# A change to a kernel

A Trainium2 kernel in raw Bass. Each change is traced through the code before it is run; then its result is given, and at the end why.

## The inputs

From the reference program:

~~~python
kernel_name = 'mk_lm_tower_d1_tok_ids768_r4_5d4cfe'
~~~

The reference program's inputs, by name, type and shape:

~~~text
x: int32 [16, 128]
mask_BS_i1_0: int32 [16, 128]
pos_BS: int32 [16, 128]
L0_tok_word_emb: float32 [30522, 192]
L0_tok_pos_emb: float32 [128, 192]
L0_tok_type_emb: float32 [2, 192]
L0_tok_gamma: float32 [192]
L0_tok_beta: float32 [192]
L0_attn_in_proj_weight: float32 [576, 192]
L0_attn_in_proj_bias: float32 [576]
L0_attn_logit_scale: float32 [12, 1, 1]
L0_attn_head_scale: float32 [12, 1, 1]
L0_attn_out_w: float32 [192, 192]
L0_attn_out_b: float32 [192]
L0_ffn_Wqk: float32 [192, 384]
L0_ffn_bqk: float32 [384]
L0_ffn_Wv: float32 [3, 192, 64]
L0_ffn_bv: float32 [3, 64]
L0_ffn_conv_w: float32 [64, 1, 3]
L0_ffn_conv_b: float32 [64]
L0_ffn_glob: float32 [4, 64]
L0_ffn_pos_bias: float32 [64, 64]
L0_ffn_Wg1: float32 [192, 32]
L0_ffn_bg1: float32 [32]
L0_ffn_Wg2: float32 [32, 3]
L0_ffn_bg2: float32 [3]
L0_ffn_Wp: float32 [192, 192]
L0_ffn_bp: float32 [192]
~~~

## The kernel

This version passes the check below. Parts that the changes do not touch are left out, as marked.

~~~python
from contextlib import ExitStack
import concourse.bass as bass
from concourse import mybir
ALU = mybir.AluOpType
ACT = mybir.ActivationFunctionType
AX = mybir.AxisListType
F32 = mybir.dt.float32
F32R = mybir.dt.float32r
F16 = mybir.dt.float16
BF16 = mybir.dt.bfloat16
I32 = mybir.dt.int32
U32 = mybir.dt.uint32
P = 128
LOG_SCALE_MAX = 4.605170185988092
MASK_Q, MASK_K = 128.0, 64.0
KEY_SCALE = 16.0
CAUSAL_OFF = -1.0e30
def block_kernel(nc, word_ids, type_ids, pos_ids, word_emb, pos_emb, type_emb, gamma, beta,
# ... lines 19 to 21 left out
    C = word_emb.shape[1]
    T = word_ids.shape[1]
    H = logit_scale.shape[0]
    D = C // H
    L = out.shape[0]
    NPOS = P // L
# ... lines 28 to 31 left out
    NG = 3
    J = H // 2
# ... lines 34 to 38 left out
    with ctx:
        def sb(name, shape, dt=F32):
            return ctx.enter_context(nc.sbuf_tensor(name, shape, dt))
        def pb(name, shape, dt=F32):
            return ctx.enter_context(nc.psum_tensor(name, shape, dt))
        def sem(name):
            return ctx.enter_context(nc.semaphore(name))
        def two(name, shape, dt=F32):
            return [sb(f"{name}{i}", shape, dt) for i in range(2)]
        ids_w = sb("ids_w", [P, T], I32)
        ids_t = sb("ids_t", [P, T], I32)
        type_f = sb("type_f", [P, T])
        pos_row_i = sb("pos_row_i", [P, T * P], I32)
        pos_row = sb("pos_row", [P, T * P])
        iota_p = sb("iota_p", [P, 1])
        pos_tab = sb("pos_tab", [P, C])
# ... lines 55 to 60 stand in the diff
        ident_h = sb("ident_h", [P, P], F16)
        ident_b = sb("ident_b", [P, P], BF16)
        minus_half = sb("minus_half", [P, 2 * H])
        eps = sb("eps", [P, 3])
        own_pos = sb("own_pos", [P, NPOS], F16)
# ... lines 66 to 71 left out
        w2_f = sb("w2_f", [P, 2, NW2])
        w2_hi = sb("w2_hi", [P, 2, NW2], F32R)
        w2_lo = sb("w2_lo", [P, 2, NW2], F32R)
        wo_f = sb("wo_f", [P, 2, C])
        wo_s = sb("wo_s", [P, 2, C])
        hs_col = sb("hs_col", [P, 2])
        wp_f = sb("wp_f", [P, 2, C])
        mm_own = sb("mm_own", [P, 2, P], F16)
        mm_sum = sb("mm_sum", [P, P], F16)
        mm_sel = sb("mm_sel", [P, J, P], F16)
        mm_lhs = sb("mm_lhs", [P, J, P], F16)
        causal = sb("causal", [P, 4, P], BF16)
        conv_c = sb("conv_c", [HD, 4])
        wg2_b = sb("wg2_b", [P, E, G1])
# ... lines 86 to 92 stand in the diff
        mv1 = two("mv1", [P, 2])
        ve1 = two("ve1", [P, 1])
        rs1 = two("rs1", [P, 1])
        nrm = two("nrm", [P, C])
        nrg = two("nrg", [P, C])
        st2 = two("st2", [P, 6])
        mv2 = two("mv2", [P, 2])
        ve2 = two("ve2", [P, 1])
        rs2 = two("rs2", [P, 1])
# ... lines 102 to 109 left out
        unit = two("unit", [P, 2 * C])
        qks = two("qks", [P, 2 * H, 4 * D], F16)
# ... lines 112 to 117 stand in the diff
        oa = two("oa", [P, 2 * P])
        ot = two("ot", [P, 2, P])
        h1t = two("h1t", [P, C])
        psA = pb("psA", [P, 512])
        psB = pb("psB", [P, 512])
        psC = pb("psC", [P, 512])
# ... lines 124 to 129 stand in the diff
        s_win = sem("w_in_loaded")
        s_w2 = sem("w2_loaded")
        s_wop = sem("w_out_loaded")
        s_misc = sem("misc_loaded")
# ... lines 134 to 140 stand in the diff
        s_ln1 = sem("rstd1_done")
# ... lines 142 to 148 stand in the diff
        s_qkv = sem("qkv_done")
        s_sq = sem("squares_done")
        s_ss = sem("square_sums")
        s_rn = sem("rnorm_done")
        s_unit = sem("unit_done")
# ... lines 154 to 159 stand in the diff
        s_mx = sem("max_done")
        s_mT = sem("max_transposed")
        s_nmt = sem("max_copied")
        s_st = sem("scores_t_done")
        s_ex = sem("exp_done")
        s_pv = sem("pv_done")
        s_rc = sem("recip_done")
        s_oa = sem("attn_out_done")
        s_oT = sem("attn_transposed")
        s_ot = sem("attn_t_copied")
        s_pr = sem("proj_done")
        s_h1 = sem("h1_done")
# ... lines 172 to 243 left out
        pX = psA
# ... lines 245 to 247 left out
        pP = [psC, psD]
        block = ctx.enter_context(nc.Block())
# ... lines 250 to 262 stand in the diff
            for s in range(hi, n + last):
                one(s)
        qk3 = psC[:, 0:2 * C].rearrange("p (h d) -> p h d", d=D)
        trb = psB[:, 256:512].bitcast(F16)
        mtb = psA[:, 256:320].bitcast(F16)
        pvo = psD[:, 256:256 + H * DA].rearrange("p (h d) -> p h d", d=DA)
        @block.sync
        def _(sp):
            sp.dma_start(ids_w[:], word_ids).then_inc(s_ids, 16)
            sp.dma_start(pos_row_i[:], pos_ids.partition_broadcast(P)).then_inc(s_tabs, 16)
            sp.dma_start(pos_tab[:], pos_emb).then_inc(s_tabs, 16)
            sp.dma_start(type_tab[:].rearrange("p a c -> p (a c)"),
                         type_emb.rearrange("a c -> (a c)").partition_broadcast(P)).then_inc(s_tabs, 16)
            sp.dma_start(ids_t[:], type_ids).then_inc(s_tabs, 16)
            sp.dma_start(wi_f[:, 0, :], w_in[0:P, :]).then_inc(s_win, 16)
            sp.wait_ge(s_zero, 1)
            sp.dma_start(wi_f[0:CB, 1, :], w_in[P:C, :]).then_inc(s_win, 16)
            sp.dma_start(wi_f[CB:CB + 1, 1, :], b_in.unsqueeze(0)).then_inc(s_win, 16)
            sp.wait_ge(s_zero, 3)
            sp.dma_start(wo_f[:, 0, :], w_out[0:P, :]).then_inc(s_wop, 16)
            sp.dma_start(wo_f[0:CB, 1, :], w_out[P:C, :]).then_inc(s_wop, 16)
            sp.dma_start(wo_f[CB:CB + 1, 1, :], b_out.unsqueeze(0)).then_inc(s_wop, 16)
            hs16 = head_scale.rearrange("h a b -> h (a b)")
            sp.dma_start(hs_col[:, 0:1], hs16[0:P // D, :].unsqueeze(1).broadcast_to([P // D, D, 1])).then_inc(s_wop, 16)
            sp.dma_start(hs_col[0:CB, 1:2], hs16[P // D:H, :].unsqueeze(1).broadcast_to([H - P // D, D, 1])).then_inc(s_wop, 16)
            sp.dma_start(wp_f[:, 0, :], w_p[0:P, :]).then_inc(s_wop, 16)
            sp.dma_start(wp_f[0:CB, 1, :], w_p[P:C, :]).then_inc(s_wop, 16)
            sp.dma_start(wp_f[CB:CB + 1, 1, :], b_p.unsqueeze(0)).then_inc(s_wop, 16)
            def store_h1(t, b):
# ... lines 292 to 300 stand in the diff
            for i in range(4):
                sp.dma_start(hb[:, 4 * i:4 * i + 4, :], src[:, 4 * i:4 * i + 4, :]).then_inc(q_h[i], 16)
            def store_out(u, b):
                wait(sp, q_o, u + 1)
                sp.dma_start(out[bass.ts(u, 2), :, :].rearrange("l n c -> n l c"), p_o[b][:]).then_inc(s_out[b], 16)
# ... lines 306 to 308 left out
            steps(sp, stages2, U, 1)
            for b in range(2):
                sp.wait_ge(s_out[b], 16 * (U // 2))
        @block.gpsimd
# ... lines 313 to 344 stand in the diff
                                       own_pos[:].unsqueeze(1).broadcast_to([P, H, NPOS]), f, None, ALU.mult).then_inc(s_pc, 1)
                pool.memset(qks[b][:, 0:H, 3 * D + NPOS:3 * D + NPOS + 1], -MASK_Q).then_inc(s_pc, 1)
                pool.memset(qks[b][:, H:2 * H, 3 * D + NPOS:3 * D + NPOS + 1], MASK_K).then_inc(s_pc, 1)
                for p in range(2):
# ... lines 349 to 389 stand in the diff
            def rnorm(t, b):
                wait(pool, s_ss, 2 * t + 2)
                pool.tensor_tensor(rno[b][:], ssc[b][:], minus_half[:], ALU.pow).then_inc(s_rn, 1)
                wait(pool, s_rn, 2 * t + 1)
                wait(pool, s_unit, t - 1)
                pool.tensor_tensor(rnk[b][:], rno[b][:], qk_scale[:], ALU.mult).then_inc(s_rn, 1)
            def unit_lo(t, b):
                wait(pool, s_uh, 2 * t + 2)
                u = unit[b][:].rearrange("p (h d) -> p h d", d=D)
                pool.tensor_tensor(qks[b][:, 0:H, D:2 * D], u[:, 0:H, :], qks[b][:, 0:H, 0:D], ALU.subtract).then_inc(s_ul, 1)
                pool.tensor_tensor(qks[b][:, H:2 * H, 2 * D:3 * D], u[:, H:2 * H, :], qks[b][:, H:2 * H, 0:D], ALU.subtract).then_inc(s_ul, 1)
# ... lines 401 to 416 stand in the diff
                                   wg2_b[:].unsqueeze(1).broadcast_to([P, 2, E, G1]), ALU.mult).then_inc(q_gp, 1)
            def rstd2(u, b):
                wait(pool, q_st, 4 * u + 4)
                pool.tensor_tensor(p_ve[b][:], p_mv[b][:, :, 1:2].rearrange("p a o -> p (a o)"), eps[:, 0:2], ALU.add).then_inc(q_rs, 1)
                wait(pool, q_rs, 2 * u + 1)
                pool.tensor_tensor(p_rs[b][:], p_ve[b][:], minus_half[:, 0:2], ALU.pow).then_inc(q_rs, 1)
# ... lines 423 to 426 left out
            steps(pool, stages2, U, 1)
        @block.scalar
        def _(act):
# ... lines 430 to 433 left out
            act.dma_start(conv_c[:, 3:4], conv_b.unsqueeze(1)).then_inc(s_misc, 16)
            act.dma_start(wg2_b[:].rearrange("p e g -> p (e g)"), w_g2.rearrange("e g -> (e g)").partition_broadcast(P)).then_inc(s_misc, 16)
            act.dma_start(bg2_b[:], b_g2.partition_broadcast(P)).then_inc(s_misc, 16)
            act.wait_ge(s_zero, 2)
            for dst, src in ((slice(0, 2 * C), w_qk), (slice(3 * C, NW2), w_g1)):
                act.dma_start(w2_f[:, 0, dst], src[0:P, :]).then_inc(s_w2, 16)
                act.dma_start(w2_f[0:CB, 1, dst], src[P:C, :]).then_inc(s_w2, 16)
            for e in range(E):
                dst = slice(2 * C + e * HD, 2 * C + (e + 1) * HD)
                act.dma_start(w2_f[:, 0, dst], w_v[e, 0:P, :]).then_inc(s_w2, 16)
                act.dma_start(w2_f[0:CB, 1, dst], w_v[e, P:C, :]).then_inc(s_w2, 16)
            act.dma_start(w2_f[CB:CB + 1, 1, 0:2 * C], b_qk.unsqueeze(0)).then_inc(s_w2, 16)
            act.dma_start(w2_f[CB:CB + 1, 1, 2 * C:3 * C], b_v.rearrange("e d -> (e d)").unsqueeze(0)).then_inc(s_w2, 16)
            act.dma_start(w2_f[CB:CB + 1, 1, 3 * C:NW2], b_g1.unsqueeze(0)).then_inc(s_w2, 16)
            act.wait_ge(s_tabs, 64)
            act.activation(pos_row[:], pos_row_i[:], ACT.Copy).then_inc(s_cs, 1)
            act.wait_ge(s_cd, 1)
# ... lines 451 to 458 stand in the diff
                act.activation(xt_hi[b][:].rearrange("p a n -> p (a n)"), psB[:, 0:2 * P], ACT.Copy).then_inc(s_hi, 1)
            def squares(t, b):
# ... lines 461 to 474 stand in the diff
            def copy_qkt(t, b, g):
                wait(act, s_tr, 3 * t + g + 1)
                wait(act, s_st, 3 * (t - 2) + g + 1)
                act.activation(qkt[b][:, g, :, :].rearrange("p a n -> p (a n)"), trb, ACT.Copy).then_inc(s_qkt, 1)
            def copy_max(t, b):
                wait(act, s_mT, t + 1)
                wait(act, s_st, 3 * (t - 1))
                act.activation(nmt[b][:], mtb, ACT.Copy).then_inc(s_nmt, 1)
            def exps(t, b, g):
                wait(act, s_st, 3 * t + g + 1)
                wait(act, s_pv, 3 * (t - 2) + g + 1)
                act.activation(et[b][:, 2 * g:2 * g + 2, :, :].rearrange("q j p c -> q p j c"),
                               psT[:, :, 0:2 * P].rearrange("q p (j c) -> q p j c", j=2),
                               ACT.Exp, scale=1.0 / KEY_SCALE).then_inc(s_ex, 1)
            def copy_ot(t, b):
                wait(act, s_oT, t + 1)
# ... lines 491 to 515 stand in the diff
                act.activation(p_xh[b][:].rearrange("p a n -> p (a n)"), pX[:], ACT.Copy).then_inc(q_hi, 1)
            def p_qkcopy(u, b):
                wait(act, q_qk, u + 1)
                wait(act, q_sc, u - 1)
                act.activation(p_qk[b][:, 0:2, :], pQ[:, 0, :].rearrange("p (a n) -> p a n", a=2), ACT.Copy).then_inc(q_qe, 1)
                act.activation(p_qk[b][0:HD, 2, :], pQ[0:HD, 1, 0:2 * P], ACT.Copy).then_inc(q_qe, 1)
                act.activation(p_qk[b][0:HD, 3, :], pQ[HD:P, 1, 0:2 * P], ACT.Copy).then_inc(q_qe, 1)
# ... lines 523 to 536 left out
            def p_ptcopy(u, b):
                wait(act, q_pT, u + 1)
                wait(act, q_pv, u - 1)
                for i in range(2):
                    act.activation(p_pt[b][:, 3 * i:3 * i + 3, :].rearrange("p a n -> p (a n)"), pP[i][:, 0:3 * P], ACT.Copy).then_inc(q_pt, 1)
            def p_ytcopy(u, b):
                wait(act, q_yT, u + 1)
                wait(act, q_pr, u - 1)
                act.activation(p_yt[b][:].rearrange("p a n -> p (a n)"), pX[:], ACT.Copy).then_inc(q_yt, 1)
# ... lines 546 to 556 left out
                    p_ytcopy(s - 1, 1 - b)
# ... lines 558 to 563 stand in the diff
            dve.memset(w2_f[:, 1, :], 0.0).then_inc(s_zero, 1)
# ... lines 565 to 570 stand in the diff
            dve.wait_ge(s_tabs, 64)
# ... lines 572 to 577 stand in the diff
                    dve.memset(tile[:, C + 1:2 * P], 0.0)
# ... lines 579 to 581 left out
                dve.memset(vaug[b][:, :, D:DA], 1.0)
# ... lines 583 to 624 stand in the diff
                                  ALU.subtract, ALU.mult).then_inc(s_xn, 1)
            def x_lo(t, b):
                wait(dve, s_hi, t + 1)
                dve.tensor_tensor(xt_lo[b][:].rearrange("p a n -> p (a n)"), psB[:, 0:2 * P],
                                  xt_hi[b][:].bitcast(F32).rearrange("p a n -> p (a n)"), ALU.subtract).then_inc(s_lo, 1)
            def square_sums(t, b):
                wait(dve, s_sq, t + 1)
                dve.tensor_reduce(ssq[b][:], sq[b][:].rearrange("p (h d) -> p h d", d=D), AX.X, ALU.add).then_inc(s_ss, 1)
                wait(dve, s_ss, 2 * t + 1)
                dve.tensor_scalar(ssc[b][:], ssq[b][:], 1e-24, None, ALU.max).then_inc(s_ss, 1)
            def units(t, b):
                wait(dve, s_rn, 2 * t + 2)
# ... lines 637 to 645 stand in the diff
            def attn_out(t, b):
                wait(dve, s_pv, 3 * t + 3)
                dve.reciprocal(rsum[b][:].unsqueeze(2), pvo[:, :, D:DA]).then_inc(s_rc, 1)
                wait(dve, s_rc, t + 1)
                wait(dve, s_oT, t - 1)
                dve.tensor_tensor(oa[b][:, 0:C].rearrange("p (h d) -> p h d", d=D), pvo[:, :, 0:D],
                                  rsum[b][:].unsqueeze(2).broadcast_to([P, H, D]), ALU.mult).then_inc(s_oa, 1)
            def residual(t, b):
                wait(dve, s_pr, t + 1)
# ... lines 655 to 693 stand in the diff
                for a in range(2):
                    dve.bn_stats(p_st[b][:, a, :], hb[:, bass.ds(2 * u + a, 1), :].rearrange("p a c -> p (a c)")).then_inc(q_st, 1)
            def p_stats_end(u, b):
                for a in range(2):
                    if isinstance(u, int):
                        wait(dve, q_st, 4 * u + 1 + a)
                    dve.bn_aggr(p_mv[b][:, a, :], p_st[b][:, a, :]).then_inc(q_st, 1)
            def p_norm(u, b):
                wait(dve, q_rs, 2 * u + 2)
                wait(dve, q_xT, u - 1)
                for a in range(2):
                    dve.tensor_scalar(p_xn[b][:, a, 0:C], hb[:, bass.ds(2 * u + a, 1), :].rearrange("p a c -> p (a c)"), p_mv[b][:, a, 0:1],
                                      p_rs[b][:, a:a + 1], ALU.subtract, ALU.mult).then_inc(q_xn, 1)
            def p_lo(u, b):
                wait(dve, q_hi, u + 1)
                dve.tensor_tensor(p_xl[b][:].rearrange("p a n -> p (a n)"), pX[:],
                                  p_xh[b][:].bitcast(F32).rearrange("p a n -> p (a n)"), ALU.subtract).then_inc(q_lo, 1)
# ... lines 711 to 816 left out
                dve.wait_ge(q_h[i], 16)
# ... lines 818 to 833 stand in the diff
            def qkv(t, b):
                wait(pe, s_lo, t + 1)
# ... lines 836 to 843 stand in the diff
                        first, last = k + c == 0, k == 2 and c == 1
                        pe.matmul(psC[:, 0:2 * C], x[:, c, :], w[:, c, 0:2 * C], start=first, stop=last)
                        m = pe.matmul(psD[:, 0:C], x[:, c, :], w[:, c, 2 * C:3 * C], start=first, stop=last)
                m.then_inc(s_qkv, 1)
            def transposes(t, b, g):
                wait(pe, s_ul, 2 * t + 2)
# ... lines 850 to 855 stand in the diff
                m.then_inc(s_tr, 1)
            def scores(t, b, g):
                wait(pe, s_qkt, 3 * t + g + 1)
                wait(pe, s_mx, 3 * t + g)
                for j in range(2):
                    for p in range(2):
                        r = slice(64 * p, 64 * p + 64)
                        m = pe.matmul(psS[:, p, j * P:(j + 1) * P], qkt[b][r, g, j, :], qkt[b][r, g, 2 + j, :], start=True, stop=True)
                m.then_inc(s_sc, 1)
# ... lines 865 to 875 stand in the diff
                        rs = slice(64 * p, 64 * p + 3 * D)
                        o = psT[:, p, j * P:(j + 1) * P]
                        pe.matmul(o, mm_lhs[r, 2 * g + j, :], nmt[b][r, :], start=True, stop=False)
                        m = pe.matmul(o, qkt[b][rs, g, 2 + j, :], qkt[b][rs, g, j, :], start=False, stop=True)
                m.then_inc(s_st, 1)
# ... lines 881 to 887 stand in the diff
                        m = pe.matmul(pvo[:, h, :], et[b][:, 2 * g + j, p, :], vaug[b][:, h, :], start=True, stop=True)
                m.then_inc(s_pv, 1)
            def out_transpose(t, b):
                wait(pe, s_oa, t + 1)
                for c in range(2):
                    m = pe.transpose(psB[:, c * P:(c + 1) * P], oa[b][:, c * P:(c + 1) * P], ident[:])
                m.then_inc(s_oT, 1)
            def project(t, b):
                wait(pe, s_ot, t + 1)
                for c in range(2):
# ... lines 898 to 939 stand in the diff
                        o = 256 * c + P * a
                        m = pe.transpose(pX[:, o:o + P], p_xn[b][:, a, c * P:(c + 1) * P], ident[:])
                m.then_inc(q_xT, 1)
            def p_qkv(u, b):
# ... lines 944 to 946 left out
                parts = [(p_xh[b], w2_hi), (p_xh[b], w2_lo), (p_xl[b], w2_hi)]
# ... lines 948 to 1059 left out
~~~

## The check

Each version is built for the chip and then run in the instruction-level simulator with its race detector on. The run must end, and the outputs must be finite and agree with the reference within bounds. A version can fail by a data race, a semaphore race, a deadlock, NaN or inf, wrong values, a read of memory that it has not written, or a refusal by the build. The simulator fills memory that was never written with NaN and refuses most reads of bytes that still belong to an earlier tile.

## Change 1, to the kernel above

~~~diff
--- before.py
+++ after.py
@@ -55,6 +55,8 @@
         type_tab = sb("type_tab", [P, 2, C])
         type_diff = sb("type_diff", [P, C])
         pos_tab0 = sb("pos_tab0", [P, C])
+        pos_parts = sb("pos_parts", [P, 3, C], BF16)
+        pos_rest = sb("pos_rest", [P, 1, C])
         gamma_b = sb("gamma_b", [P, C])
         beta_b = sb("beta_b", [P, C])
         ident = sb("ident", [P, P])
@@ -86,7 +88,7 @@
         bg2_b = sb("bg2_b", [P, E])
         word = sb("word", [P, T, C])
         h0 = sb("h0", [P, T, C])
-        onehot = two("onehot", [P, P])
+        onehot = two("onehot", [P, P], BF16)
         emb_a = two("emb_a", [P, C])
         emb_b = two("emb_b", [P, C])
         st1 = two("st1", [P, 6])
@@ -112,6 +114,7 @@
         qkt = two("qkt", [P, NG, 4, P], F16)
         nmx = two("nmx", [P, P], F16)
         nmt = two("nmt", [P, P], F16)
+        vnew = two("vnew", [P, C])
         vaug = two("vaug", [P, H, DA])
         et = two("et", [P, J, 2, P])
         rsum = two("rsum", [P, H])
@@ -124,6 +127,8 @@
         psD = pb("psD", [P, 512])
         psS = pb("psS", [P, 2, 512])
         psT = pb("psT", [P, 2, 512])
+        LAST = 4
+        LO = LAST + 2
         s_ids = sem("ids_loaded")
         s_tabs = sem("tables_loaded")
         s_zero = sem("weights_zeroed")
@@ -134,7 +139,7 @@
         s_pc = sem("pool_constants")
         s_cs = sem("setup_act")
         s_cd = sem("setup_dve")
-        s_word = [sem(f"word_rows_{i}") for i in range(4)]
+        s_word = [sem(f"word_rows_{i}") for i in range(LO + 1)]
         s_oh = sem("onehot_built")
         s_pos = sem("pos_rows_out")
         s_e1 = sem("embed_dve")
@@ -142,7 +147,8 @@
         s_aff = sem("affine_done")
         s_ln2 = sem("rstd2_done")
         s_xn = sem("xn_done")
-        s_nd = sem("norm_dve")
+        s_nd = sem("stats2_dve")
+        s_nrm = sem("embedding_normalised")
         s_xT = sem("x_transposed")
         s_hi = sem("x_hi_copied")
         s_lo = sem("x_lo_made")
@@ -154,6 +160,7 @@
         s_uh = sem("unit_hi")
         s_ul = sem("unit_lo")
         s_v = sem("v_copied")
+        s_va = sem("v_augmented")
         s_tr = sem("qk_transposed")
         s_qkt = sem("qkt_copied")
         s_sc = sem("scores_done")
@@ -250,13 +257,15 @@
         def wait(eng, s, value):
             if not isinstance(value, int) or value > 0:
                 eng.wait_ge(s, value)
-        def steps(eng, stages, n, last):
+        def steps(eng, stages, n, last, enter=None):
             lo = last + 2
             hi = lo + (n - lo) // 2 * 2
             def one(s):
                 stages(s, s % 2, lambda off: 0 <= s - off < n)
             for s in range(lo):
                 one(s)
+            if enter:
+                enter()
             with eng.Fori(lo, hi - 1, 2) as s:
                 for k in range(2):
                     stages(s + k, (lo + k) % 2, lambda off: True)
@@ -292,9 +301,9 @@
                 wait(sp, s_h1, t + 1)
                 sp.dma_start(h_scratch[bass.ts(t, P), :], h1t[b][:]).then_inc(s_st1[b], 16)
             def stages(s, b, on):
-                if on(3):
-                    store_h1(s - 3, 1 - b)
-            steps(sp, stages, T, 3)
+                if on(4):
+                    store_h1(s - 4, b)
+            steps(sp, stages, T, LAST)
             for b in range(2):
                 sp.wait_ge(s_st1[b], 16 * (T // 2))
             src = h_scratch.rearrange("(n l) c -> n l c", l=L)
@@ -313,32 +322,29 @@
         def _(pool):
             pool.iota(iota_p[:], pattern=[[0, 1]], base=0, channel_multiplier=1,
                       allow_small_or_imprecise_dtypes=True).then_inc(s_pc, 1)
-            pool.memset(minus_half[:], -0.5).then_inc(s_pc, 1)
             pool.memset(ident[:], 0.0).then_inc(s_pc, 1)
-            pool.wait_ge(s_pc, 3)
+            pool.wait_ge(s_pc, 2)
             pool.affine_select(out=ident[:], in_=ident[:], compare_op=ALU.not_equal, fill=1.0, base=0,
                                pattern=[[-1, P]], channel_multiplier=1).then_inc(s_pc, 1)
             pool.wait_ge(s_ids, 16)
             def gather(t):
                 pool.indirect_dma_start(
                     word[:, t, :], None, word_emb,
-                    bass.IndirectOffsetOnAxis(ids_w[:, t:t + 1].bitcast(U32), 0)).then_inc(s_word[min(t, 3)], 16)
-            gather(0)
-            gather(1)
-            pool.wait_ge(s_pc, 4)
+                    bass.IndirectOffsetOnAxis(ids_w[:, t:t + 1].bitcast(U32), 0)).then_inc(s_word[min(t, LO)], 16)
+            for t in range(3):
+                gather(t)
+            pool.wait_ge(s_pc, 3)
             pool.tensor_copy(ident_h[:], ident[:]).then_inc(s_pc, 1)
             pool.tensor_copy(ident_b[:], ident[:]).then_inc(s_pc, 1)
             pool.memset(own_pos[:], 1.0).then_inc(s_pc, 1)
-            pool.wait_ge(s_pc, 7)
+            pool.wait_ge(s_pc, 6)
             pool.affine_select(out=own_pos[:], in_=own_pos[:], compare_op=ALU.is_ge, fill=0.0, base=0,
                                pattern=[[-L, NPOS]], channel_multiplier=1).then_inc(s_pc, 1)
-            pool.wait_ge(s_pc, 8)
+            pool.wait_ge(s_pc, 7)
             pool.affine_select(out=own_pos[:], in_=own_pos[:], compare_op=ALU.is_ge, fill=0.0, base=L - 1,
                                pattern=[[L, NPOS]], channel_multiplier=-1).then_inc(s_pc, 1)
-            for b in range(2):
-                pool.memset(qks[b][:], 0.0).then_inc(s_pc, 1)
-                pool.memset(nmx[b][:], 0.0).then_inc(s_pc, 1)
-            pool.wait_ge(s_pc, 13)
+            pool.wait_ge(s_pc, 8)
+            pool.wait_ge(s_zero, 4)
             for b in range(2):
                 for h0_, f in ((0, MASK_Q), (H, MASK_K)):
                     pool.tensor_scalar(qks[b][:, h0_:h0_ + H, 3 * D:3 * D + NPOS],
@@ -349,41 +355,37 @@
                     o = 64 * p + J
                     pool.tensor_scalar(nmx[b][:, o:o + NPOS], own_pos[:], MASK_Q, None, ALU.mult).then_inc(s_pc, 1)
                     pool.memset(nmx[b][:, o + NPOS:o + NPOS + 1], -MASK_Q).then_inc(s_pc, 1)
-            gather(2)
-            for t in range(3, T):
-                gather(t)
-            pool.memset(mm_own[:], MASK_K).then_inc(s_pc, 1)
-            pool.memset(mm_sel[:], 0.0).then_inc(s_pc, 1)
-            c0 = 13 + 2 * 8
-            assert c0 == 29
-            for p in range(2):
-                r0 = 64 * p + J
-                pool.wait_ge(s_pc, c0 + 2 + 4 * p)
-                pool.affine_select(out=mm_own[:, p, :], in_=mm_own[:, p, :], compare_op=ALU.is_ge, fill=0.0,
-                                   base=L * r0, pattern=[[1, P]], channel_multiplier=-L).then_inc(s_pc, 1)
-                pool.affine_select(out=mm_sel[:], in_=mm_sel[:], compare_op=ALU.not_equal, fill=1.0,
-                                   base=-64 * p, pattern=[[-1, J], [0, P]], channel_multiplier=1).then_inc(s_pc, 1)
-                pool.wait_ge(s_pc, c0 + 4 + 4 * p)
-                pool.affine_select(out=mm_own[:, p, :], in_=mm_own[:, p, :], compare_op=ALU.is_ge, fill=0.0,
-                                   base=L - 1 - L * r0, pattern=[[-1, P]], channel_multiplier=L).then_inc(s_pc, 1)
-                pool.wait_ge(s_pc, c0 + 5 + 4 * p)
-                pool.affine_select(out=mm_own[:, p, :], in_=mm_own[:, p, :], compare_op=ALU.not_equal, fill=MASK_K,
-                                   base=-(r0 + NPOS), pattern=[[0, P]], channel_multiplier=1).then_inc(s_pc, 1)
-            pool.wait_ge(s_pc, c0 + 10)
-            pool.tensor_tensor(mm_sum[:], mm_own[:, 0, :], mm_own[:, 1, :], ALU.add).then_inc(s_pc, 1)
-            pool.wait_ge(s_pc, c0 + 11)
-            pool.tensor_tensor(mm_lhs[:], mm_sel[:], mm_sum[:].unsqueeze(1).broadcast_to([P, J, P]), ALU.add).then_inc(s_pc, 1)
-            pool.memset(causal[:], 0.0).then_inc(s_pc, 1)
-            pool.wait_ge(s_pc, c0 + 13)
-            pool.affine_select(out=causal[:], in_=causal[:], compare_op=ALU.is_ge, fill=CAUSAL_OFF, base=0,
-                               pattern=[[0, 4], [-1, P]], channel_multiplier=1).then_inc(s_pc, 1)
-            def rstd(ve, rs, mv, eps, s_in, v_in, s_own, t):
-                wait(pool, s_in, v_in)
+            def late_constants():
+                pool.memset(mm_own[:], MASK_K).then_inc(s_pc, 1)
+                pool.memset(mm_sel[:], 0.0).then_inc(s_pc, 1)
+                c0 = 8 + 2 * 8
+                for p in range(2):
+                    r0 = 64 * p + J
+                    pool.wait_ge(s_pc, c0 + 2 + 4 * p)
+                    pool.affine_select(out=mm_own[:, p, :], in_=mm_own[:, p, :], compare_op=ALU.is_ge, fill=0.0,
+                                       base=L * r0, pattern=[[1, P]], channel_multiplier=-L).then_inc(s_pc, 1)
+                    pool.affine_select(out=mm_sel[:], in_=mm_sel[:], compare_op=ALU.not_equal, fill=1.0,
+                                       base=-64 * p, pattern=[[-1, J], [0, P]], channel_multiplier=1).then_inc(s_pc, 1)
+                    pool.wait_ge(s_pc, c0 + 4 + 4 * p)
+                    pool.affine_select(out=mm_own[:, p, :], in_=mm_own[:, p, :], compare_op=ALU.is_ge, fill=0.0,
+                                       base=L - 1 - L * r0, pattern=[[-1, P]], channel_multiplier=L).then_inc(s_pc, 1)
+                    pool.wait_ge(s_pc, c0 + 5 + 4 * p)
+                    pool.affine_select(out=mm_own[:, p, :], in_=mm_own[:, p, :], compare_op=ALU.not_equal, fill=MASK_K,
+                                       base=-(r0 + NPOS), pattern=[[0, P]], channel_multiplier=1).then_inc(s_pc, 1)
+                pool.wait_ge(s_pc, c0 + 10)
+                pool.tensor_tensor(mm_sum[:], mm_own[:, 0, :], mm_own[:, 1, :], ALU.add).then_inc(s_pc, 1)
+                pool.wait_ge(s_pc, c0 + 11)
+                pool.tensor_tensor(mm_lhs[:], mm_sel[:], mm_sum[:].unsqueeze(1).broadcast_to([P, J, P]), ALU.add).then_inc(s_pc, 1)
+                pool.memset(causal[:], 0.0).then_inc(s_pc, 1)
+                pool.wait_ge(s_pc, c0 + 13)
+                pool.affine_select(out=causal[:], in_=causal[:], compare_op=ALU.is_ge, fill=CAUSAL_OFF, base=0,
+                                   pattern=[[0, 4], [-1, P]], channel_multiplier=1).then_inc(s_pc, 1)
+            def rstd(ve, rs, mv, eps, s_own, t):
                 pool.tensor_tensor(ve[:], mv[:, 1:2], eps, ALU.add).then_inc(s_own, 1)
                 wait(pool, s_own, 2 * t + 1)
                 pool.tensor_tensor(rs[:], ve[:], minus_half[:, 0:1], ALU.pow).then_inc(s_own, 1)
             def affine(t, b):
-                wait(pool, s_nd, 3 * t + 1)
+                wait(pool, s_nrm, t + 1)
                 pool.tensor_tensor(nrg[b][:], nrm[b][:], gamma_b[:], ALU.mult).then_inc(s_aff, 1)
                 wait(pool, s_aff, 2 * t + 1)
                 pool.tensor_tensor(h0[:, bass.ds(t, 1), :].rearrange("p a c -> p (a c)"), nrg[b][:], beta_b[:], ALU.add).then_inc(s_aff, 1)
@@ -401,16 +403,24 @@
             pool.wait_ge(s_misc, 16 * 7)
             pool.wait_ge(s_cd, 5)
             def stages(s, b, on):
-                if on(0):
-                    rstd(ve1[b], rs1[b], mv1[b], eps[:, 2:3], s_e1, 4 * s + 4, s_ln1, s)
+                if on(1):
+                    wait(pool, s_nd, 2 * s)
+                    rstd(ve2[1 - b], rs2[1 - b], mv2[1 - b], eps[:, 0:1], s_ln2, s - 1)
+                if on(2):
+                    rnorm(s - 2, b)
+                if on(0):
+                    wait(pool, s_e1, 4 * s + 4)
+                    rstd(ve1[b], rs1[b], mv1[b], eps[:, 2:3], s_ln1, s)
                 if on(2):
                     unit_lo(s - 2, b)
                 if on(0):
                     affine(s, b)
-                    rstd(ve2[b], rs2[b], mv2[b], eps[:, 0:1], s_nd, 3 * s + 3, s_ln2, s)
-                if on(1):
-                    rnorm(s - 1, 1 - b)
-            steps(pool, stages, T, 3)
+                if isinstance(s, int) and s < LO:
+                    for t in range(3 + 3 * s, min(6 + 3 * s, T)):
+                        gather(t)
+                    if s == 0:
+                        late_constants()
+            steps(pool, stages, T, LAST)
             def gate(u, b):
                 wait(pool, q_rl, u + 1)
                 pool.tensor_tensor(p_rw[b][:], p_rl[b][:].unsqueeze(2).broadcast_to([P, 2, E, G1]),
@@ -451,8 +461,9 @@
             act.activation(qk_scale[:, 0:H], lscale_min[:], ACT.Exp).then_inc(s_cs, 1)
             act.wait_ge(s_win, 48)
             act.activation(wi_hi[:], wi_f[:], ACT.Copy).then_inc(s_cs, 1)
-            act.wait_ge(s_w2, 16 * 13)
-            act.activation(w2_hi[:], w2_f[:], ACT.Copy).then_inc(s_cs, 1)
+            def late_setup():
+                act.wait_ge(s_w2, 16 * 13)
+                act.activation(w2_hi[:], w2_f[:], ACT.Copy).then_inc(s_cs, 1)
             def x_hi(t, b):
                 wait(act, s_xT, t + 1)
                 wait(act, s_qkv, t - 1)
@@ -461,14 +472,16 @@
                 wait(act, s_qkv, t + 1)
                 wait(act, s_ss, 2 * (t - 1) - 1)
                 act.activation(sq[b][:], psC[:, 0:2 * C], ACT.Square).then_inc(s_sq, 1)
-                wait(act, s_pv, 3 * (t - 1))
-                act.activation(vaug[b][:, :, 0:D], psD[:, 0:C].rearrange("p (h d) -> p h d", d=D), ACT.Copy).then_inc(s_v, 1)
+                wait(act, s_va, t - 1)
+                act.activation(vnew[b][:], psD[:, 0:C], ACT.Copy).then_inc(s_v, 1)
             def unit_hi(t, b):
                 wait(act, s_unit, t + 1)
                 wait(act, s_tr, 3 * (t - 1))
                 u = unit[b][:].rearrange("p (h d) -> p h d", d=D)
                 q = qks[b][:, 0:H, :].rearrange("p h (a x) -> p h a x", x=2 * D)[:, :, :, 0:D]
                 k = qks[b][:, H:2 * H, 0:2 * D].rearrange("p h (a x) -> p h a x", x=D)
+                if isinstance(t, int) and t == 0:
+                    act.wait_ge(s_pc, 24)
                 act.activation(qks[b][:, 0:H, 0:D], u[:, 0:H, :], ACT.Copy)
                 act.activation(qks[b][:, 0:H, 2 * D:3 * D], u[:, 0:H, :], ACT.Copy).then_inc(s_uh, 1)
                 act.activation(k, u[:, H:2 * H, :].unsqueeze(2).broadcast_to([P, H, 2, D]), ACT.Copy).then_inc(s_uh, 1)
@@ -491,25 +504,24 @@
                 wait(act, s_pr, t - 1)
                 act.activation(ot[b][:].rearrange("p a n -> p (a n)"), psB[:, 0:2 * P], ACT.Copy).then_inc(s_ot, 1)
             def stages(s, b, on):
-                if on(3):
-                    exps(s - 3, 1 - b, 0)
+                for g in range(NG):
+                    if on(4):
+                        exps(s - 4, b, g)
+                    if on(3):
+                        copy_qkt(s - 3, 1 - b, g)
+                if on(1):
+                    x_hi(s - 1, 1 - b)
                 if on(2):
                     unit_hi(s - 2, b)
                 if on(1):
-                    x_hi(s - 1, 1 - b)
+                    squares(s - 1, 1 - b)
                 if on(3):
-                    exps(s - 3, 1 - b, 1)
-                    exps(s - 3, 1 - b, 2)
-                if on(1):
-                    squares(s - 1, 1 - b)
-                if on(2):
-                    for g in range(NG):
-                        copy_qkt(s - 2, b, g)
-                if on(3):
-                    copy_ot(s - 3, 1 - b)
-                if on(2):
-                    copy_max(s - 2, b)
-            steps(act, stages, T, 3)
+                    copy_max(s - 3, 1 - b)
+                if on(4):
+                    copy_ot(s - 4, b)
+                if isinstance(s, int) and s == 1:
+                    late_setup()
+            steps(act, stages, T, LAST)
             def p_hi(u, b):
                 wait(act, q_xT, u + 1)
                 wait(act, q_vg, u - 1)
@@ -558,6 +570,9 @@
             steps(act, stages2, U, 1)
         @block.vector
         def _(dve):
+            for b in range(2):
+                dve.memset(qks[b][:].rearrange("p h x -> p (h x)").bitcast(U32), 0)
+                dve.memset(nmx[b][:].bitcast(U32), 0)
             dve.memset(eps[:, 0:2], 1e-5)
             dve.memset(eps[:, 2:3], 1e-12)
             dve.memset(wi_f[:, 1, :], 0.0).then_inc(s_zero, 1)
@@ -565,6 +580,7 @@
             dve.memset(wo_f[:, 1, :], 0.0)
             dve.memset(wp_f[:, 1, :], 0.0)
             dve.memset(hs_col[:], 1.0).then_inc(s_zero, 1)
+            dve.memset(minus_half[:], -0.5).then_inc(s_zero, 1)
             dve.wait_ge(s_misc, 16 * 7)
             dve.tensor_scalar(lscale_min[:], lscale[:], LOG_SCALE_MAX, None, ALU.min).then_inc(s_cd, 1)
             dve.memset(qk_scale[:, H:2 * H], KEY_SCALE).then_inc(s_cd, 1)
@@ -572,6 +588,14 @@
             dve.tensor_tensor(type_diff[:], type_tab[:, 1, :], type_tab[:, 0, :], ALU.subtract).then_inc(s_cd, 1)
             dve.tensor_tensor(pos_tab0[:], pos_tab[:], type_tab[:, 0, :], ALU.add).then_inc(s_cd, 1)
             dve.tensor_copy(type_f[:], ids_t[:]).then_inc(s_cd, 1)
+            dve.wait_ge(s_cd, 4)
+            dve.tensor_copy(pos_parts[:, 0, :], pos_tab0[:]).then_inc(s_cd, 1)
+            dve.wait_ge(s_cd, 6)
+            dve.tensor_tensor(pos_rest[:, 0, :], pos_tab0[:], pos_parts[:, 0, :], ALU.subtract).then_inc(s_cd, 1)
+            dve.wait_ge(s_cd, 7)
+            dve.tensor_copy(pos_parts[:, 1, :], pos_rest[:, 0, :]).then_inc(s_cd, 1)
+            dve.wait_ge(s_cd, 8)
+            dve.tensor_tensor(pos_parts[:, 2, :], pos_rest[:, 0, :], pos_parts[:, 1, :], ALU.subtract).then_inc(s_cd, 1)
             for b in range(2):
                 for tile in (xn[b], oa[b]):
                     dve.memset(tile[:, C:C + 1], 1.0)
@@ -583,42 +607,48 @@
                 dve.memset(p_v[b][:, :, HD:HD + 1], 1.0).then_inc(s_cd, 1)
             dve.wait_ge(s_cs, 3)
             dve.tensor_tensor(wi_lo[:], wi_f[:], wi_hi[:].bitcast(F32), ALU.subtract).then_inc(s_cd, 1)
-            dve.wait_ge(s_wop, 16 * 8)
-            for c in range(2):
-                dve.tensor_scalar(wo_s[:, c, :], wo_f[:, c, :], hs_col[:, c:c + 1], None, ALU.mult).then_inc(s_cd, 1)
-            dve.wait_ge(s_cs, 4)
-            dve.tensor_tensor(w2_lo[:], w2_f[:], w2_hi[:].bitcast(F32), ALU.subtract).then_inc(s_cd, 1)
+            def late_setup():
+                dve.wait_ge(s_wop, 16 * 8)
+                for c in range(2):
+                    dve.tensor_scalar(wo_s[:, c, :], wo_f[:, c, :], hs_col[:, c:c + 1], None, ALU.mult).then_inc(s_cd, 1)
+                dve.wait_ge(s_cs, 4)
+                dve.tensor_tensor(w2_lo[:], w2_f[:], w2_hi[:].bitcast(F32), ALU.subtract).then_inc(s_cd, 1)
             def build_onehot(t, b):
                 wait(dve, s_pos, t - 1)
                 dve.tensor_scalar(onehot[b][:], pos_row[:, bass.ts(t, P)], iota_p[:, 0:1], None, ALU.is_equal).then_inc(s_oh, 1)
             def embed(t, b):
-                if isinstance(t, int) and t < 3:
+                if isinstance(t, int) and t < LO:
                     dve.wait_ge(s_word[t], 16)
-                elif isinstance(t, int) and t == 3:
-                    dve.wait_ge(s_word[3], 16 * (T - 3))
+                if not isinstance(t, int) or t >= 1:
+                    wait(dve, s_nd, 2 * (t - 1) + 1)
                 dve.scalar_tensor_tensor(emb_a[b][:], type_diff[:], type_f[:, bass.ds(t, 1)],
                                          word[:, bass.ds(t, 1), :].rearrange("p a c -> p (a c)"), ALU.mult, ALU.add).then_inc(s_e1, 1)
+                if not isinstance(t, int) or t >= 1:
+                    stats2_end(t - 1, 1 - b)
                 wait(dve, s_e1, 4 * t + 1)
                 wait(dve, s_pos, t + 1)
                 dve.tensor_tensor(emb_b[b][:], emb_a[b][:], psA[:, 0:C], ALU.add).then_inc(s_e1, 1)
                 wait(dve, s_e1, 4 * t + 2)
                 dve.bn_stats(st1[b][:], emb_b[b][:]).then_inc(s_e1, 1)
-                wait(dve, s_e1, 4 * t + 3)
-                if not isinstance(t, int) or t + 1 < T:
-                    build_onehot(t + 1, 1 - b)
+            def embed_end(t, b):
+                if isinstance(t, int):
+                    wait(dve, s_e1, 4 * t + 3)
                 dve.bn_aggr(mv1[b][:], st1[b][:]).then_inc(s_e1, 1)
             def normalise(t, b):
                 wait(dve, s_ln1, 2 * t + 2)
                 wait(dve, s_aff, 2 * (t - 2) + 1)
-                dve.tensor_scalar(nrm[b][:], emb_b[b][:], mv1[b][:, 0:1], rs1[b][:, 0:1], ALU.subtract, ALU.mult).then_inc(s_nd, 1)
+                dve.tensor_scalar(nrm[b][:], emb_b[b][:], mv1[b][:, 0:1], rs1[b][:, 0:1], ALU.subtract, ALU.mult).then_inc(s_nrm, 1)
             def stats2(t, b):
                 wait(dve, s_aff, 2 * t + 2)
+                wait(dve, s_ln2, 2 * t - 2)
                 dve.bn_stats(st2[b][:], h0[:, bass.ds(t, 1), :].rearrange("p a c -> p (a c)")).then_inc(s_nd, 1)
             def stats2_end(t, b):
                 if isinstance(t, int):
-                    wait(dve, s_nd, 3 * t + 2)
+                    wait(dve, s_nd, 2 * t + 1)
                 dve.bn_aggr(mv2[b][:], st2[b][:]).then_inc(s_nd, 1)
-            def normalise2(t, b):
+            def normalise2(t, b, more=None):
+                if more:
+                    more()
                 wait(dve, s_ln2, 2 * t + 2)
                 wait(dve, s_xT, t - 1)
                 dve.tensor_scalar(xn[b][:, 0:C], h0[:, bass.ds(t, 1), :].rearrange("p a c -> p (a c)"), mv2[b][:, 0:1], rs2[b][:, 0:1],
@@ -637,9 +667,15 @@
                 wait(dve, s_ul, 2 * (t - 1))
                 dve.tensor_tensor(unit[b][:].rearrange("p (h d) -> p h d", d=D), qk3,
                                   rnk[b][:].unsqueeze(2).broadcast_to([P, 2 * H, D]), ALU.mult).then_inc(s_unit, 1)
+            def augment_v(t, b):
+                wait(dve, s_v, t + 1)
+                wait(dve, s_pv, 3 * (t - 1))
+                dve.tensor_copy(vaug[b][:, :, 0:D], vnew[b][:].rearrange("p (h d) -> p h d", d=D)).then_inc(s_va, 1)
             def maxima(t, b, g):
                 wait(dve, s_sc, 3 * t + g + 1)
                 wait(dve, s_mT, t - 1)
+                if isinstance(t, int) and t == 0:
+                    dve.wait_ge(s_pc, 24)
                 dst = nmx[b][:].rearrange("q (p x) -> q p x", p=2)[:, :, 2 * g:2 * g + 2]
                 dve.tensor_reduce(dst, psS[:, :, 0:2 * P].rearrange("q p (j c) -> q p j c", j=2), AX.X, ALU.max,
                                   negate=True).then_inc(s_mx, 1)
@@ -655,39 +691,42 @@
                 if not isinstance(t, int) or t >= 2:
                     wait(dve, s_st1[b], (t - b) * 8)
                 dve.tensor_tensor(h1t[b][:], psA[:, 0:C], h0[:, bass.ds(t, 1), :].rearrange("p a c -> p (a c)"), ALU.add).then_inc(s_h1, 1)
-            dve.wait_ge(s_pc, 29)
             dve.wait_ge(s_cs, 2)
-            dve.wait_ge(s_cd, 11)
-            build_onehot(0, 0)
+            dve.wait_ge(s_cd, 12)
             def stages(s, b, on):
+                if on(0):
+                    build_onehot(s, b)
+                if on(1):
+                    stats2(s - 1, 1 - b)
+                if on(0):
+                    embed(s, b)
+                elif on(1):
+                    stats2_end(s - 1, 1 - b)
+                if on(1):
+                    normalise2(s - 1, 1 - b, (lambda: wait(dve, s_e1, 4 * s + 3)) if on(0) else None)
+                if on(0):
+                    embed_end(s, b)
+                if on(3):
+                    maxima(s - 3, 1 - b, 0)
+                    augment_v(s - 3, 1 - b)
+                    maxima(s - 3, 1 - b, 1)
+                if on(4):
+                    attn_out(s - 4, b)
+                if on(1):
+                    x_lo(s - 1, 1 - b)
+                if on(3):
+                    maxima(s - 3, 1 - b, 2)
                 if on(2):
                     units(s - 2, b)
                 if on(0):
-                    embed(s, b)
-                if on(1):
-                    x_lo(s - 1, 1 - b)
-                if on(3):
-                    attn_out(s - 3, 1 - b)
-                if on(0):
                     normalise(s, b)
                 if on(1):
                     square_sums(s - 1, 1 - b)
-                if on(2):
-                    maxima(s - 2, b, 0)
-                if on(0):
-                    stats2(s, b)
-                if on(2):
-                    if on(0):
-                        wait(dve, s_nd, 3 * s + 2)
-                    maxima(s - 2, b, 1)
-                if on(0):
-                    stats2_end(s, b)
-                    normalise2(s, b)
-                if on(2):
-                    maxima(s - 2, b, 2)
-                if on(3):
-                    residual(s - 3, 1 - b)
-            steps(dve, stages, T, 3)
+                if on(4):
+                    residual(s - 4, b)
+                if isinstance(s, int) and s == 1:
+                    late_setup()
+            steps(dve, stages, T, LAST, lambda: dve.wait_ge(s_word[LO], 16 * (T - LO)))
             def p_stats(u, b):
                 if isinstance(u, int):
                     dve.wait_ge(q_h[u // 2], 16)
@@ -818,16 +857,19 @@
             steps(dve, stages2, U, 1)
         @block.tensor
         def _(pe):
-            pe.wait_ge(s_pc, 4)
-            pe.wait_ge(s_cd, 4)
+            pe.wait_ge(s_pc, 3)
+            pe.wait_ge(s_cd, 9)
             def pos_rows(t, b):
                 wait(pe, s_oh, t + 1)
-                wait(pe, s_nmt, t - 2)
-                wait(pe, s_h1, t - 3)
-                pe.matmul(psA[:, 0:C], onehot[b][:], pos_tab0[:], start=True, stop=True).then_inc(s_pos, 1)
+                wait(pe, s_nmt, t - 3)
+                wait(pe, s_h1, t - 4)
+                for k in range(3):
+                    m = pe.matmul(psA[:, 0:C], onehot[b][:], pos_parts[:, k, :], start=(k == 0), stop=(k == 2))
+                m.then_inc(s_pos, 1)
             def x_transpose(t, b):
                 wait(pe, s_xn, t + 1)
-                wait(pe, s_ot, t - 2)
+                wait(pe, s_ot, t - 4)
+                wait(pe, s_qkt, 3 * (t - 1) if not isinstance(t, int) else 3 * min(t - 1, T))
                 for c in range(2):
                     m = pe.transpose(psB[:, c * P:(c + 1) * P], xn[b][:, c * P:(c + 1) * P], ident[:])
                 m.then_inc(s_xT, 1)
@@ -836,8 +878,8 @@
                 wait(pe, s_unit, t)
                 wait(pe, s_v, t)
                 if isinstance(t, int) and t == 0:
-                    pe.wait_ge(s_cd, 8)
-                wait(pe, s_oa, t - 1)
+                    pe.wait_ge(s_cd, 12)
+                wait(pe, s_oa, t - 2)
                 parts = [(xt_hi[b], wi_hi), (xt_hi[b], wi_lo), (xt_lo[b], wi_hi)]
                 for k, (x, w) in enumerate(parts):
                     for c in range(2):
@@ -850,6 +892,9 @@
                 wait(pe, s_qkt, 3 * t + g)
                 if g == 0:
                     wait(pe, s_lo, t + 2 if not isinstance(t, int) else min(t + 2, T))
+                    wait(pe, s_ot, t - 1)
+                    if isinstance(t, int) and t == 0:
+                        pe.wait_ge(s_pc, 24)
                 for i in range(4):
                     h0_ = (i // 2) * H + 4 * g + 2 * (i % 2)
                     m = pe.transpose(trb[:, i * P:(i + 1) * P], qks[b][:, h0_:h0_ + 2, :].rearrange("p h x -> p (h x)"), ident_h[:])
@@ -865,11 +910,13 @@
             def max_transpose(t, b):
                 wait(pe, s_mx, 3 * t + 3)
                 wait(pe, s_h1, t - 1)
-                wait(pe, s_e1, 4 * (t + 2) + 2 if not isinstance(t, int) else 4 * min(t + 2, T - 1) + 2)
+                wait(pe, s_e1, 4 * (t + 3) + 2 if not isinstance(t, int) else 4 * min(t + 3, T - 1) + 2)
                 pe.transpose(mtb, nmx[b][:], ident_h[:]).then_inc(s_mT, 1)
             def scores_t(t, b, g):
                 wait(pe, s_nmt, t + 1)
                 wait(pe, s_ex, 3 * t + g)
+                if isinstance(t, int) and t + g == 0:
+                    pe.wait_ge(s_pc, 38)
                 for j in range(2):
                     for p in range(2):
                         r = slice(64 * p, 64 * p + 64)
@@ -881,7 +928,8 @@
             def weighted(t, b, g):
                 wait(pe, s_ex, 3 * t + g + 1)
                 if g == 0:
-                    wait(pe, s_v, t + 2 if not isinstance(t, int) else min(t + 2, T))
+                    wait(pe, s_v, t + 3 if not isinstance(t, int) else min(t + 3, T))
+                    wait(pe, s_va, t + 1)
                 for j in range(2):
                     for p in range(2):
                         h = 4 * g + 2 * j + p
@@ -898,42 +946,48 @@
                     m = pe.matmul(psA[:, 0:C], ot[b][:, c, :], wo_s[:, c, :], start=(c == 0), stop=(c == 1))
                 m.then_inc(s_pr, 1)
             def stages(s, b, on):
+                if on(4):
+                    scores_t(s - 4, b, 0)
                 if on(3):
-                    scores_t(s - 3, 1 - b, 0)
+                    transposes(s - 3, 1 - b, 0)
+                if on(4):
+                    scores_t(s - 4, b, 1)
+                    weighted(s - 4, b, 0)
                 if on(0):
                     pos_rows(s, b)
+                if on(3):
+                    scores(s - 3, 1 - b, 0)
+                    transposes(s - 3, 1 - b, 1)
+                if on(4):
+                    scores_t(s - 4, b, 2)
+                    weighted(s - 4, b, 1)
+                if on(3):
+                    scores(s - 3, 1 - b, 1)
+                    transposes(s - 3, 1 - b, 2)
+                if on(4):
+                    weighted(s - 4, b, 2)
                 if on(1):
                     x_transpose(s - 1, 1 - b)
                 if on(3):
-                    scores_t(s - 3, 1 - b, 1)
-                    weighted(s - 3, 1 - b, 0)
-                    scores_t(s - 3, 1 - b, 2)
-                    weighted(s - 3, 1 - b, 1)
-                    weighted(s - 3, 1 - b, 2)
+                    scores(s - 3, 1 - b, 2)
                 if on(1):
                     qkv(s - 1, 1 - b)
-                if on(2):
-                    transposes(s - 2, b, 0)
-                for g in range(NG):
-                    if on(2):
-                        scores(s - 2, b, g)
-                        if g + 1 < NG:
-                            transposes(s - 2, b, g + 1)
                 if on(3):
-                    wait(pe, s_qkt, 3 * (s - 3) + 6 if not isinstance(s, int) else 3 * min(s - 1, T))
-                    out_transpose(s - 3, 1 - b)
-                if on(2):
-                    max_transpose(s - 2, b)
-                if on(3):
-                    wait(pe, s_nmt, s - 1 if not isinstance(s, int) else min(s - 1, T))
-                    project(s - 3, 1 - b)
-            pe.wait_ge(s_pc, 43)
-            steps(pe, stages, T, 3)
+                    max_transpose(s - 3, 1 - b)
+                if on(4):
+                    if isinstance(s, int):
+                        wait(pe, s_lo, min(s, T))
+                    else:
+                        wait(pe, s_lo, s)
+                    out_transpose(s - 4, b)
+                    wait(pe, s_nmt, s - 2 if not isinstance(s, int) else min(s - 2, T))
+                    project(s - 4, b)
+            steps(pe, stages, T, LAST)
             def p_xT(u, b):
                 wait(pe, q_xn, 2 * u + 2)
                 if isinstance(u, int) and u == 0:
                     pe.wait_ge(s_h1, T)
-                    pe.wait_ge(s_cd, 11)
+                    pe.wait_ge(s_cd, 15)
                 wait(pe, q_yt, u - 1)
                 for c in range(2):
                     for a in range(2):
~~~

### Trace

1. Hunks in order.
- New SBUF tensors: `pos_parts` [P,3,C] BF16, `pos_rest`, `vnew`. `onehot` becomes BF16.
- `LAST = 4`, `LO = 6`. `s_word` becomes seven semaphores. `s_nrm` and `s_va` are new.
- `steps` gains `enter`. The SP store moves to offset 4.
- Pool drops its `minus_half`, `qks` and `nmx` memsets. All `s_pc` counts shift, `late_constants` moves into step 0, and stages and gathers are reordered.
- ACT delays the `w2_hi` copy, writes `vnew` instead of `vaug`, and adds `s_pc` 24 to `unit_hi(0)`.
- DVE takes over the memsets, splits `pos_tab0` into three parts, delays `wo_s` and `w2_lo`, reorders its stages, and removes `dve.wait_ge(s_pc, 29)`.
- PE runs three position matmuls, moves waits and reorders to a depth of five.

2. Do the `s_pc` constants agree? iota 1, ident memset 2, ident affine 3 (behind wait 2), `ident_h` 4, `ident_b` 5, own_pos memset 6, its affines 7 and 8. Each `b` adds 2 + 2 + 4 = 8, so 24 = `c0`. Then mm_own 25, mm_sel 26, p=0 gives 27 to 30, p=1 gives 31 to 34, mm_sum 35, mm_lhs 36, causal memset 37, affine 38. PE's waits of 3, 24 and 38 match.

3. `s_zero`: wi_f 1, w2_f 2, hs_col 3, `minus_half` 4. Pool's `wait_ge(s_zero, 4)` precedes its use of `minus_half` and its partial writes of `qks` and `nmx`, whose memsets stand earlier in the DVE queue, which is strict FIFO. The U32 views halve an even F16 count, so they are legal.

4. `s_cd`: 1 to 5 as before, parts 6, 7, 8, 9, `p_v` 10 and 11, `wi_lo` 12, `wo_s` 13 and 14, `w2_lo` 15. The waits 4, 6, 7 and 8 each cover the producer just before. PE waits 9 for the parts, 12 for `wi_lo`, 15 for `w2_lo`. ACT's `s_cs` still counts 4 with `w2_hi`.

5. The three matmuls use `start=(k == 0)`, so one group accumulates in psA; BF16 times BF16 into fp32 PSUM is legal. Three bf16 terms of about 8 bits each recover roughly the fp32 table, and the one-hot is exact.

6. The removed `dve.wait_ge(s_pc, 29)` was DVE's setup wait on Pool. What did it cover? It covered `qks`, `nmx`, and also `iota_p`. Replacements exist for the first two: `maxima` at t=0 waits `s_pc` 24, as do `unit_hi` and `transposes`.
For `iota_p`, the reader is `build_onehot`: `dve.tensor_scalar(onehot[b][:], pos_row[...], iota_p[:, 0:1], None, ALU.is_equal)`. At s=0 it is the first instruction of the first stage. Its own wait is `wait(dve, s_pos, t - 1)` = -1, which emits nothing.

7. Does an indirect chain order Pool's `iota(...).then_inc(s_pc, 1)` before that read? DVE's earlier printed waits are `s_misc` 112, `s_tabs` 64, `s_cd` values, `s_cs` 3 and 2.
- `s_tabs` is raised by four SP DMAs that precede any SP wait.
- `s_cs` is raised by ACT, whose printed waits there are `s_zero` 2, `s_tabs` 64, `s_cd` 1 and `s_win` 48. `s_win` comes from SP DMAs behind `s_zero` 1, a DVE increment.
- `s_misc` has three printed DMAs on ACT; lines 430 to 433 are left out and stand at the head of the ACT block.
- `s_cd` and `s_zero` are DVE's own.

None of these printed sources waits on `s_pc`, `s_word` or any other Pool increment. Lines 579 to 581, in the DVE setup, are left out; no printed line shows a wait there.
The `s_word[0]` wait stands in `embed`, after `build_onehot(0)`. `s_pos` and `s_ln1` are also later. So a Pool write and a Vector read of the same 128×4 bytes have no edge between them. Engines are unsynchronized in the Trainium skill's architecture page, so the early start of the iota orders nothing.

8. Would the value be stale in practice? Pool issues iota first while DVE spends microseconds on DMAs, so the value is probably right. The ordering is still absent, and a race detector reports the pair whatever the times.

9. Do the reordered stages deadlock? Middle trip s:
- Pool `rstd2(s-1)` waits `s_nd` 2s. DVE supplies it in `embed(s)` through `stats2_end(s-1)`, before `normalise2(s-1)` waits on `s_ln2`.
- Pool `rnorm(s-2)` needs `square_sums(s-2)`, done in DVE's step s-1.
- PE `weighted(s-4)` waits `s_v` s-1 and `s_va` s-3, both supplied in step s-1.
- `scores(s-3,2)` follows `x_transpose(s-1)`, which needs `normalise2(s-1)`, early in DVE's step. `maxima(…,2)` stands after `x_lo(s-1)`, which needs only that transpose and ACT's `x_hi`.
- `qkv(s-1)` waits `s_unit` s-1, from `units(s-2)`, after maxima 2, whose scores PE has already issued.

No cycle appears.

10. PSUM sharing. psB: `x_transpose` waits `s_qkt` 3(s-2), which covers `copy_qkt(s-3)`; `transposes` waits `s_lo` s-1 and `s_ot` s-4; `out_transpose` waits `s_lo` s. In the drain, `scores(s-3,2)` has already waited on the last qkt copy. psD: `qkv(s-1)` waits `s_oa` s-3, after `attn_out(s-4)`. `vnew[b]` reuse waits `s_va` t-1, which covers its reader at t-2. These close.

11. Gathers: s=0 issues t=3 to 5, and later steps issue three each. `s_word[0..5]` each serve one DMA. `s_word[6]` is awaited at its full sum `16 * (T - LO)` in `enter`, so no partial count is used.

12. Weighing: counts, buffer reuse and stage order hold. The one fault found is the unordered `iota_p` read in `build_onehot(0)`, exposed by removing the `s_pc` 29 wait; it holds on every schedule and comes before any output. The forecast is a data race on `iota_p` between Pool and Vector.

Verdict before the run: it fails with a data race (chance of passing: 17 in 100).

### Result

The version failed with a data race.

~~~text
RaceCondition: Single-core race (core 0)
READ(iota_p) without proper synchronization with prior op WRITE(iota_p) which is Pool instruction #6, but this READ is only synchronized with Pool instructions through #4.
Prior Instruction I-156 :  PL Iota out=[dt.float32@iota_p_set:[[1, 128], [1, 1]]] pattern=[[0, 1]] base=0 channel_multiplier=1  update:S[pool_constants]++1
Current Instruction I-1141 : DVE TensorScalarPtr wait:S[setup_dve]>=12 out=[dt.bfloat16@onehot0_set:[[128, 128], [1, 128]]] in=[dt.float32@pos_row_set:[[2048, 128], [1, 128]], dt.float32@iota_p_set:[[1, 128], [1, 1]]] op0=AluOpType.is_equal reverse0=False op1=AluOpType.bypass reverse1=False apply_transpose=False is_tensor_scalar_addr=False is_scalar_tensor_tensor=False is_tensor_tensor_scan=False negate_second_output=False  update:S[onehot_built]++1
~~~

## Trying a fix

Steps 6 and 7 of the trace found this fault. `WRITE(iota_p)`, I-156, is Pool #6; the Vector read, I-1141, is synchronized only through Pool #4 by `S[setup_dve]>=12`. One `s_pc` wait before the stages must order the iota before every `build_onehot`.

~~~diff
--- before.py
+++ after.py
@@ -692,4 +692,5 @@
                     wait(dve, s_st1[b], (t - b) * 8)
                 dve.tensor_tensor(h1t[b][:], psA[:, 0:C], h0[:, bass.ds(t, 1), :].rearrange("p a c -> p (a c)"), ALU.add).then_inc(s_h1, 1)
+            dve.wait_ge(s_pc, 2)
             dve.wait_ge(s_cs, 2)
             dve.wait_ge(s_cd, 12)
~~~

A count of 2 takes in the iota and the `ident` memset, and the third increment already stands behind Pool's own `wait_ge(s_pc, 2)`, so no uncounted increment races. Pool raises both before any wait on Vector, so no cycle arises. The partial writes of `qks` and `nmx` keep their waits for 24. The remaining risk is a second fault in the reordered stages or the left-out lines that the first report hid; the printed counts close. Chance of passing: 86 in 100.

The patched version passed the check.

The run confirms that an `s_pc` wait before the stages closes the race and that no second fault hid behind it; the patched version was not run on a chip. It cures the fault, giving up only DVE's start ahead of two Pool instructions: the count takes in the `ident` memset, where 1 would reach the iota. A t == 0 wait inside `build_onehot` would also serve. "only through Pool #4 by `S[setup_dve]>=12`" misreads the message: `setup_dve` is raised by DVE itself, and nothing says which edge gives #4.

## Why change 1 failed

The rule that decides comes from the Trainium skill's architecture page: engines synchronize only through semaphores. In the first kernel `dve.wait_ge(s_pc, 29)` stood before `build_onehot(0, 0)` and covered the iota.

On a chip the missing edge is real, but Pool issues the iota first and DVE waits on DMAs, so whether a stale value would be read is unclear; not run.

The trace in hindsight. Steps 6 and 7 decided it, and the message confirms the pair.

Step 7, "`s_win` comes from SP DMAs behind `s_zero` 1", is false for one of three: the `wi_f[:, 0, :]` DMA is issued before that wait. The conclusion stands.

Step 11, "later steps issue three each", is false. The message's `pos_row` row of 2048 gives T = 16, so s=1 to 3 issue three, s=4 issues one and s=5 none.

Step 7 noted lines 430 to 433 and 579 to 581 as left out; the message settles that they supply no edge. Step 8's view that the value is probably right is not run. The patched version settles, for the simulator, the counts, stage order and PSUM sharing of steps 2 to 5 and 9 to 11.

To carry over. When a change removes or postpones a wait that covered many constants, list every buffer written before its old count, and find for each the wait, direct or through a chain of other engines, that now precedes its first reader or writer on that engine and on each engine that relied on the wait through a chain, small operands such as an iota column included.
